# A change to a kernel

A Trainium2 kernel in raw Bass. Each change is traced through the code before it is run; then its result is given, and at the end why.

## The inputs

The reference program's inputs, by name, type and shape:

~~~text
x: float32 [8, 1024, 512]
ctx_1024: float32 [8, 1024, 512]
g_xattn: float32 [1]
g_ffn: float32 [1]
L0_xattn_w_q: float32 [512, 512]
L0_xattn_w_k: float32 [512, 512]
L0_xattn_w_v: float32 [512, 512]
L0_ffn_W1: float32 [2048, 512]
L0_ffn_b1: float32 [2048]
L0_ffn_W2: float32 [512, 2048]
L0_ffn_b2: float32 [512]
~~~

## The kernel

This version passes the check below. Parts that the changes do not touch are left out, as marked.

~~~python
from contextlib import ExitStack
import math
import concourse.bass as bass
from concourse import mybir
ALU = mybir.AluOpType
ACT = mybir.ActivationFunctionType
AX = mybir.AxisListType
F32 = mybir.dt.float32
F16 = mybir.dt.float16
I32 = mybir.dt.int32
P = 128
HI, LO = 0, 1
PASSES = ((HI, HI), (LO, HI), (HI, LO))
def gated_block(nc, x, ctxT, g_xattn, g_ffn, wqT, wkT, wv, w1T, b1c, w2T, b2, out):
    B, _, NQ, DC, QS = ctxT.shape
    S = NQ * QS
    N, D = x.shape
    FC = b1c.shape[1]
    NT = N // P
    TB = S // P
# ... lines 21 to 38 left out
    with es:
# ... lines 40 to 45 left out
        a_s = sb("a_s", [P, 2, DC, D], F16)
        wv_s = sb("wv_s", [P, 2, DC, D], F16)
        raw = sb("raw", [P, DC * S])
        ctx_s = sb("ctx_s", [P, 2, 2, DC, S], F16)
        tT = sb("tT", [P, 2, 2, DC, 2 * P], F16)
        v_s = sb("v_s", [P, 2, 2, TB, D], F16)
        xnT = sb("xnT", [P, 2, 2, DC, 2 * P], F16)
# ... lines 53 to 56 left out
        p32 = sb("p32", [P, S])
        p_s = sb("p_s", [P, 2, 2, S], F16)
        pT = sb("pT", [P, 2, 2, TB, P], F16)
        w1_s = sb("w1_s", [P, DC, FC * P], F16)
        v_work = sb("v_work", [P, 8192], F16)
        vr = sb("vr", [P, 3, D // 2])
        WR = 2
# ... lines 64 to 70 left out
        ones = sb("ones", [P, P])
# ... lines 72 to 83 left out
        cmax = sb("cmax", [P, NQ + 1])
# ... lines 85 to 91 left out
        wqk_in = ctx_s[:, 1, :, :, :].rearrange("p a c s -> p (a c s)").bitcast(F32) \
            .rearrange("p (w c d) -> p w c d", w=2, c=DC)
        prod_in = v_s[:, 1, :, :, :].rearrange("p a t d -> p (a t d)").bitcast(F32) \
            .rearrange("p (w c d) -> p w c d", w=2, c=DC)
        wv32 = prod_in[:, 0]
        raw_q = raw[:, :].rearrange("p (q c s) -> p q c s", q=NQ, c=DC)
# ... lines 98 to 101 left out
        w2_s = raw[:, :].bitcast(F16).rearrange("p (f d) -> p f d", d=D)
        x2_in = v_work[:, :].bitcast(F32).rearrange("p (t d) -> p t d", d=D)
        yT = [ctx_s[:, g].rearrange("p a c s -> p (a c s)")[:, 0:14 * 4 * P]
# ... lines 105 to 123 left out
        s_ps = ps("s_ps", [P, S])
        e_ps = ps("e_ps", [P, S])
        v_ps = ps("v_ps", [P, D])
# ... lines 127 to 130 left out
        vp_a, vp_b, vp_c = e_ps[:, 0:D // 2], v_ps[:, 0:D // 2], e_ps[:, D:D + D // 2]
        vp_b0 = e_ps[:, D + D // 2:2 * D]
        bank_a, bank_b, bank_c = [v_ps[:, :], o_ps[:, :]], m_ps[:, :], t_ps[:, :, :].rearrange("p a n -> p (a n)")
        x_in = [sem(f"x_in{i}") for i in range(8)]
        ctx_in = [sem(f"ctx_in{q}") for q in range(NQ)]
        w_qk_in = [sem(f"w_qk_in{c}") for c in range(DC)]
# ... lines 137 to 144 left out
        ctx_max, ctx_col, ctx_diag = sem("ctx_max"), sem("ctx_col"), sem("ctx_diag")
# ... lines 146 to 184 left out
        wmx = col(C_ALLW + 2, 2 * DC).rearrange("p (w c) -> p w c", w=2)
        wmp, wbound = col(C_ALLW + 2 + 2 * DC, DC), col(C_ALLW + 2 + 3 * DC)
# ... lines 187 to 193 left out
        PLAIN = 2
        NP = (NT - PLAIN * TB) // 2
        SPLIT_AT, PRE_AT, MAIN_AT, LAST_AT = (TB * (PLAIN - 1) + n for n in (4, 5, 6, 7))
        FIRST_SPLITS = {5: (0,), 6: (1, 2), 7: (3,)}
        def pair(t, at):
            u, odd = divmod(t - at, 2)
            return u if not odd and 0 <= u < NP else None
        def ctx_landed(batch, q):
            return 16 * (batch + 1 - q % 2)
        def pair_at(u):
            b, q = PLAIN + u // NQ, u % NQ
            return b, q, b % 2
        def nth_of(u, n):
            return 3 * u + n
        V11, V22, V21 = 1, 2, 3
        B12_DONE, BD_DONE, B21_DONE = 1, 2, 3
        EARLY_MAX = {2: (1, 0), 3: (1, 2)}
        MAX_AT = {2: (1, (1,)), 3: (1, (3,)), 8: (2, (0, 1)), 10: (2, (2,)), 11: (2, (3,))}
        for b in range(PLAIN + 1, B):
            for q, at in enumerate((-3, -1, 1, 3)):
                MAX_AT[TB * (b - 1) + at] = (b, (q,))
        SCALE_AT = {TB * (b - 1) + 4: b for b in range(1, B)}
        W_PLAN = {**{t: "S" for t in range(TB, 2 * TB)}, **{t: "S" for t in range(2 * TB + 1, 3 * TB + 1)},
                  **{t: "T" for t in (29, 30, 32, 37, 38, 40, 45, 46, 53, 54, 55, 56)}}
        TOTAL_SLOTS = {2 * TB: 0, 3 * TB + 1: 1}
        W_LATE = 4
        LATE_UNIT = {0: (0, 1), 1: (2,), 2: (3,)}
        def w_late_at(j):
            return (p32[:, :], p_s[:, 0].rearrange("p a s -> p (a s)").bitcast(F32),
                    p_s[:, 1].rearrange("p a s -> p (a s)").bitcast(F32))[j % 3]
        W_CHUNKS = [(src, dst, k) for src, dst in ((w1T, w1_s), (w2T, w2_s)) for k in range(DC * FC * P // WCH)]
        W_FIRST = NQ * (B - 1 - PLAIN)
        NW = len(W_CHUNKS)
        W_STEPS = []
        for at, kinds in W_PLAN.items():
            for kind in kinds:
                W_STEPS.append((at, kind, sum(k == kind for _, k, _ in W_STEPS)))
        def w_turn(t, kind):
            return [(m, n) for m, (at, k, n) in enumerate(W_STEPS) if at == t and k == kind]
        def w_dst(n):
            _, dst, k = W_CHUNKS[n]
# ... lines 235 to 240 stand in the diff
            return it * (BODY // 2) * 32 + (s // 2 + 2) * 32
        def turned_before(it, s):
            return it * BODY * 16 + 16 * ((s + LN_LEAD) - (s + LN_LEAD) % 2)
        NU, UG = NG * 4, 4
        ORDER = (0, 2, 1, 3)
        TILE = (0, 2, 1, 3)
        FIRST_Y = NT - 7
        B22, B11, B21, T1, T2, T3, T4 = range(7)
        def rows_at(q):
            n = 0 if q < 2 else 3 if q == 2 else 1 + q % 2
            return rows8[n], rows7[n]
        def x2_at(g, i):
            return x_ring[:, 4 + i] if g % 3 == 2 else x2_in[:, (i, (6, 4, 7, 5)[i])[g % 3]]
        X2_SPARE = ctx_s[:, 0].rearrange("p a c s -> p (a c s)")[:, 14 * 4 * P:16 * 4 * P].bitcast(F32)
        def x2_first(e):
            g, i = e // GT, TILE[e % GT]
            if g:
                return x2_at(g, i)
            return (X2_SPARE, g32[:, 1], x_ring[:, 0], x_ring[:, 1])[e]
        def rows_step(g):
            return 0 if g == 1 else 4 * g - 5
        EARLY = 6
        ROWS_Q0 = {rows_step(g): g for g in range(2, NG)}
        ROWS_Q1 = {0: 1, **{rows_step(g) + 1: g for g in range(2, NG)}}
        BIAS = {2: 0, 4: 1, **{rows_step(g) + 2: g for g in range(2, NG)}}
        def t_bank(s):
            if s == -1:
                return o_ps[:, :].rearrange("p (a n) -> p a n", a=2)
            if s == 0:
                return e_ps[:, 0:D].rearrange("p (a n) -> p a n", a=2)
            return t_ps[:, :, :]
        def o_bank(last, s):
            return e_ps[:, 0:D] if last and s == BODY else o_ps[:, :]
        def v_diagonal(par, a, q):
            return v_s[:, par, a, 2 * q:2 * q + 2].rearrange("p t (h n) -> p (t h) n", h=2)[:, 0:4:3]
        block = es.enter_context(nc.Block())
        @block.sync
        def _(sp):
            def load_x(tile):
                sp.dma_start(x_ring[:, tile], x_tiles[tile]).then_inc(x_in[tile], 16)
            for c in range(DC):
                sp.dma_start(wqk_in[:, 0, c], wqT[:, c]).then_inc(w_qk_in[c], 16)
                if c == 0:
                    load_x(0)
            for t in range(2, 4):
                load_x(t)
            def load_ctx(batch, q):
# ... lines 288 to 290 left out
                sp.dma_start(raw_q[:, q], ctx_batches[batch][:, q]).then_inc(ctx_in[q], 16)
            def load_weights(m):
                if m >= WR:
                    _, kind, n = W_STEPS[m - WR]
                    sp.wait_ge(w_summed if kind == "S" else w_ternary, n + 1)
                src, _, k = W_CHUNKS[W_STEPS[m][2]]
                sp.dma_start(w_in[:, m % WR], src[:, k * WCH:(k + 1) * WCH]).then_inc(w_loaded[m % WR], 16)
            def load_late(j):
# ... lines 299 to 306 left out
                src, _, k = W_CHUNKS[n]
# ... lines 308 to 326 left out
            def turn_row(it, s, last=False):
                t = it * BODY + s
                k = t + XT_LEAD
                if s + XT_LEAD >= 4:
                    sp.wait_ge(t_mm, k - 2)
                    sp.sem_inc(turn_free, 1)
                pr, q = ((s + XT_LEAD) // 2) % 2, (s + XT_LEAD) % 2
                turn(k, s % 2, xnT[:, pr, :, :, q * P:(q + 1) * P])
# ... lines 335 to 346 left out
            def slot(it, s, last=False):
                t = it * BODY + s
                if t > 1 and (not last or t + XT_LEAD < NT):
                    turn_row(it, s, last)
                if not last or t + 6 < NT:
                    sp.wait_ge(x2_stored[(s + 6) % 8], it * (BODY // 8) * 16 + ((s - 2) // 8 + 2) * 16)
                    sp.dma_start(x_ring[:, (s + 6) % 8], x_tiles[t + 6]).then_inc(x_in[(s + 6) % 8], 16)
                u = pair(t, PRE_AT)
                if u is not None and u + NQ < NP:
                    load_ctx(PLAIN + 1 + u // NQ, u % NQ)
                if last and t == NT - 8:
                    sp.wait_ge(s_mm, NT - TB)
                    for i in range(8):
                        sp.wait_ge(x2_stored[i], 2 * 16)
                    load_first(0)
                if last and t in (NT - 7, NT - 6, NT - 5):
                    load_first(t - NT + 8)
                if last and t == NT - 4:
                    sp.wait_ge(sums_split, NP)
                    load_second(0)
                    load_second(2)
                if last and t == NT - 3:
                    sp.wait_ge(vp_mm[3], NP)
                    load_second(1)
                    load_second(3)
                if last and t in (FIRST_Y + 3, FIRST_Y + 5):
                    turn_y((t - FIRST_Y - 3) // 2)
                if not last or t < NT:
                    turn_p(it, s)
                for m, (at, _, _) in enumerate(W_STEPS):
                    if at == t + 1:
                        load_weights(m)
                sp.wait_ge(o_done, t + O0)
                sp.dma_start(out_tiles[t - 1], x_ring[:, (s - 1) % 8]).then_inc(x2_stored[(s - 1) % 8], 16)
                if t == 1:
                    for q in range(NQ):
                        load_ctx(1, q)
                for q in FIRST_SPLITS.get(t - 1, ()):
                    load_ctx(2, q)
            for i in range(8):
                sp.sem_inc(x2_stored[i], 16)
            for r in range(2):
                sp.sem_inc(p_turned[r], 32)
            sp.sem_inc(pv_mm, PV0)
            sp.sem_inc(o_done, O0)
            sp.sem_inc(y_done, GT)
            turn_row(0, -4)
            turn_row(0, -3)
# ... lines 395 to 404 stand in the diff
                for s in range(1, BODY + 1):
                    slot(it, s)
            for s in range(1, BODY + 1):
                slot(TURNS - 1, s, last=True)
            for i in range(8):
                sp.wait_ge(x2_stored[i], 16 * (NT // 8 + 1))
            load_group(2)
            for j in range(3):
                load_late(j)
            for g in range(NG):
                if g and g + 2 < NG:
                    sp.wait_ge(y_done, (g + 1) * GT)
                    load_group(g + 2)
                if g + 1 < NG:
                    if g:
                        sp.wait_ge(h_mm[4], g * UG)
                    else:
                        sp.wait_ge(s_mm, NT)
                    turn_y(2 * g + 2)
                    if g == 0:
                        load_late(3)
                    turn_y(2 * g + 3)
                for i in range(GT):
                    sp.wait_ge(y_done, (g + 1) * GT + i + 1)
                    sp.dma_start(out_tiles[g * GT + i], y_out[:, i]).then_inc(y_stored[i], 16)
            for i in range(4):
                sp.wait_ge(y_stored[i], X2_ALL + 16 * NG)
        @block.gpsimd
        def _(pool):
            g = nc.gpsimd
            g.memset(ones[:, :], 1.0).then_inc(consts, 1)
            g.dma_start(b1_s[:, :], b1c).then_inc(b1_in, 16)
            g.dma_start(col(C_G0), g_xattn.partition_broadcast(P)).then_inc(small_in, 16)
            g.dma_start(col(C_G1), g_ffn.partition_broadcast(P)).then_inc(small_in, 16)
            g.memset(minus_half[:, :], -0.5).then_inc(consts, 1)
            g.memset(cmax[:, :], TINY).then_inc(consts, 1)
            g.memset(ident[:, :], 0.0).then_inc(consts, 1)
            g.memset(causal[:, :], 0.0).then_inc(consts, 1)
            pool.wait_ge(consts, 5)
            g.affine_select(out=ident[:, :], in_=ident[:, :], compare_op=ALU.not_equal, fill=1.0, base=0,
                            pattern=[[-1, P]], channel_multiplier=1).then_inc(consts, 1)
            g.affine_select(out=causal[:, :], in_=causal[:, :], compare_op=ALU.is_ge, fill=NEG, base=0,
# ... lines 447 to 456 left out
            def weight_parts():
                b11, b12 = wv32[:, 0:2, 0:D // 2], wv32[:, 0:2, D // 2:D]
                b21, b22 = wv32[:, 2:4, 0:D // 2], wv32[:, 2:4, D // 2:D]
                pool.wait_ge(w_v_in, 16 * DC)
# ... lines 461 to 466 left out
            def ctx_parts(u):
                b, q, _ = pair_at(u)
                a11, a12 = raw_q[:, q, 0:2, 0:P], raw_q[:, q, 2:4, 0:P]
                a21, a22 = raw_q[:, q, 0:2, P:2 * P], raw_q[:, q, 2:4, P:2 * P]
                pool.wait_ge(ctx_in[q], ctx_landed(b, q))
# ... lines 472 to 564 left out
        def _(act):
            a = nc.scalar
            for c in range(DC):
# ... lines 568 to 570 left out
            for c in range(DC):
                act.dma_start(wv32[:, c], wv[:, c]).then_inc(w_v_in, 16)
            def ctx_upper(batch, par, q):
                act.wait_ge(ctx_scaled, batch + 1)
                cols = slice(q * 2 * P, (q + 1) * 2 * P)
                a.activation(ctx_s[:, par, HI, :, cols], raw_q[:, q], ACT.Copy,
                             scale=csc[:, :]).then_inc(ctx_hi, 1)
# ... lines 578 to 600 left out
            def v12_upper(u):
                _, q, par = pair_at(u)
                act.wait_ge(vp_mm[3], u + 1)
                a.activation(v_s[:, par, HI, 2 * q, D // 2:D], vp_a, ACT.Copy, scale=V_DOWN).then_inc(vb_hi, 1)
            def vd_upper(u):
                _, q, par = pair_at(u)
# ... lines 607 to 609 left out
            def v21_upper(u):
                _, q, par = pair_at(u)
                act.wait_ge(vb_sum, nth_of(u, V21))
                a.activation(v_s[:, par, HI, 2 * q + 1, 0:D // 2], vr[:, 2], ACT.Copy, scale=V_DOWN).then_inc(vb_hi, 1)
            def softmax(it, s):
# ... lines 615 to 619 left out
                a.activation(p32[:, 0:w], s_ps[:, 0:w], ACT.Exp, bias=ebias[:, r:r + 1],
                             scale=esc[:, (s // TB) % 2:(s // TB) % 2 + 1],
                             accum_out=rowsum[:, r:r + 1]).then_inc(p_exp, 1)
# ... lines 623 to 625 left out
            def sum_weight(m, n):
                act.wait_ge(w_loaded[m % WR], 16 * (m // WR + 1))
                a.activation(w_junk(n), w_in[:, m % WR], ACT.Abs, accum_out=wsum[:, n:n + 1]).then_inc(w_summed, 1)
# ... lines 629 to 639 left out
            def v_upper(it, s):
                j, par = (s + 1) % TB, ((s + 1) // TB) % 2
                act.wait_ge(v_mm, it * BODY + s + 2)
                a.activation(v_s[:, par, HI, j], v_ps[:, :], ACT.Copy, scale=V_DOWN).then_inc(v_hi, 1)
            def slot(it, s, last=False):
# ... lines 645 to 658 left out
                    v_first(pre)
                if tail is not None:
                    v21_upper(tail)
                if not last or t + LN_LEAD < NT:
                    rows_upper(it, s)
                for q in FIRST_SPLITS.get(t, ()):
                    ctx_upper(1, 1, q)
                if t == 4:
                    weight_parts_upper()
                if t + 1 < PLAIN * TB:
                    v_upper(it, s)
                if t == 1:
                    ctx_upper(0, 0, 3)
                if pre == 0:
                    v_first(pre)
                if main is not None:
                    v12_upper(main)
                    vd_upper(main)
                if split is not None:
                    b, q, par = pair_at(split)
                    ctx_upper(b, par, q)
                for m, n in w_turn(t, "S"):
                    sum_weight(m, n)
                if last and t in (FIRST_Y + 2, FIRST_Y + 4):
                    y_upper((t - FIRST_Y) // 2 - 1)
            def unit_copy(U):
                act.wait_ge(h_mm[1], U + 1)
                a.activation(rr[:, R1], bank_a[U % 2], ACT.Copy).then_inc(r1_out, 1)
            def y_upper(q):
                r8, r7 = rows_at(q)
                act.wait_ge(y_comb, 4 * q + 4)
                if q == 1:
                    act.wait_ge(y_turned[0], 16)
                if q == 2:
                    for i in range(2):
                        act.wait_ge(x_turned[i], 16 * NT)
                if q >= 4:
                    act.wait_ge(y_turned[q % 2], 16 * (q // 2))
                a.activation(r7[:, HI].rearrange("p o n -> p (o n)"), r8[:, 1:8].rearrange("p o n -> p (o n)"),
                             ACT.Copy).then_inc(y_hi, 1)
            def wv_bound():
                act.wait_ge(w_v_in, 16 * DC)
# ... lines 701 to 708 stand in the diff
            rows_upper(0, -4)
            wv_bound()
            act.wait_ge(a_scaled, 1)
            for m in range(DC):
                act.wait_ge(a_mm, m + 1)
                a.activation(a_s[:, HI, m], a_ps[m], ACT.Copy, scale=col(C_SA)).then_inc(a_hi, 1)
                if m == 1:
                    rows_upper(0, -3)
            ctx_bound(0)
            rows_upper(0, -2)
# ... lines 719 to 729 stand in the diff
            slot(0, 0)
            ctx_upper(0, 0, 2)
            for it in range(TURNS - 1):
                for s in range(1, BODY + 1):
                    slot(it, s)
            for s in range(1, BODY + 1):
                slot(TURNS - 1, s, last=True)
            def gelu(U, n, j, half, src):
                f = U % UG * 4 + j
                a.activation(g32n[:, j, half * 2 * P:(half + 1) * 2 * P], src, ACT.Gelu, bias=b1_s[:, f:f + 1],
                             scale=1.0 / YN).then_inc(g_act, 1)
            def upper(U, n, needs):
                j = ORDER[n]
                act.wait_ge(g_act, 8 * U + needs)
                a.activation(g_s[:, U % 2, j, HI], g32n[:, j], ACT.Copy, scale=col(C_SG)).then_inc(g_hi, 1)
            def halves(src, p):
                return src[:, p * 2 * P:(p + 1) * 2 * P]
            def unit_top(U):
                if U == 0:
                    act.wait_ge(h_mm[6], U + 1)
                    a.activation(rr[:, R2], bank_a[U % 2], ACT.Copy).then_inc(r2_out, 1)
                act.wait_ge(c11_sum, U + 1)
                if U:
                    act.wait_ge(g_split, 4 * U - 2)
                for p in range(2):
                    gelu(U, p, 2 * p, 0, halves(rr[:, R1], p))
                if U:
                    act.wait_ge(h_mm[6], U + 1)
                    a.activation(rr[:, R2], bank_a[U % 2], ACT.Copy).then_inc(r2_out, 1)
                act.wait_ge(c12_sum, U + 1)
                for p in range(2):
                    gelu(U, 2 + p, 2 * p, 1, halves(rr[:, R2], p))
                upper(U, 0, 3)
                act.wait_ge(h_mm[7], U + 1)
                a.activation(rr[:, R3], bank_a[U % 2], ACT.Copy).then_inc(r3_out, 1)
                upper(U, 1, 4)
            def unit_end(U):
                act.wait_ge(c22_sum, U + 1)
                if U:
                    act.wait_ge(g_split, 4 * U)
                for p in range(2):
                    gelu(U, 4 + p, 2 * p + 1, 1, halves(rr[:, R3], p))
# ... lines 772 to 791 left out
        def _(dve):
            v = nc.vector
            links = [0]
            def linked(ins):
                links[0] += 1
                ins.then_inc(link, 1)
                dve.wait_ge(link, links[0])
            def power_scale(mx, pw, scale, top):
                linked(v.tensor_scalar(mx, mx, TINY, None, ALU.max))
                linked(v.tensor_scalar(pw.bitcast(I32), mx.bitcast(I32), 0x7F800000, None, ALU.bitwise_and))
                linked(v.reciprocal(scale, pw))
                linked(v.tensor_scalar(scale, scale, top, None, ALU.mult))
            def ctx_lower(batch, par, q):
                dve.wait_ge(ctx_hi, 4 * batch + q + 1)
                cols = slice(q * 2 * P, (q + 1) * 2 * P)
                v.scalar_tensor_tensor(out=ctx_s[:, par, LO, :, cols], in0=raw_q[:, q], scalar=csc[:, :],
                                       in1=ctx_s[:, par, HI, :, cols], op0=ALU.mult,
                                       op1=ALU.subtract).then_inc(ctx_split, 1)
            def weights_max(c):
                dve.wait_ge(w_qk_in[c], 32)
                v.tensor_reduce(wmx[:, :, c], wqk_in[:, :, c], AX.X, ALU.max,
                                apply_absolute_value=True).then_inc(wqk_max, 1)
            def bound_product():
                dve.wait_ge(wqk_max, DC)
                linked(v.tensor_tensor(wmp[:, :], wmx[:, 0], wmx[:, 1], ALU.mult))
                v.tensor_reduce(wbound[:, :], wmp[:, :], AX.X, ALU.add).then_inc(a_bound, 1)
            def scale_product():
                dve.wait_ge(a_bound_all, 1)
                linked(v.tensor_copy(col(C_MA), BOUND))
                power_scale(col(C_MA), col(C_PA), col(C_SA), TOP)
                v.tensor_scalar(col(C_EA), col(C_PA), 1.0 / (XN * T_DOWN * TOP * TOP_V * math.sqrt(D)), None,
                                ALU.mult).then_inc(a_scaled, 1)
            def product_lower():
                for m in range(DC):
                    dve.wait_ge(a_hi, m + 1)
                    v.scalar_tensor_tensor(out=a_s[:, LO, m], in0=a_ps[m], scalar=col(C_SA), in1=a_s[:, HI, m],
                                           op0=ALU.mult, op1=ALU.subtract).then_inc(a_split, 1)
            def wv_max():
                dve.wait_ge(b1_in, 16)
                v.tensor_reduce(col(C_BMAX), b1_s[:, :], AX.X, ALU.max, apply_absolute_value=True).then_inc(wmax, 1)
                dve.wait_ge(wmax, 2)
                for w in range(2):
                    v.tensor_scalar(dg[:, w], ident[:, :], col(C_WMAX + w), None, ALU.mult).then_inc(w_diag, 1)
            def scale_wv():
                dve.wait_ge(wmax_all, 1)
                linked(v.tensor_reduce(col(C_ALLW, 2), MAXES.rearrange("p (w n) -> p w n", w=2), AX.X, ALU.max))
                linked(v.tensor_scalar(col(C_ALLW + 1), col(C_ALLW + 1), float(D), None, ALU.add))
                power_scale(col(C_ALLW, 2), col(C_PW, 2), col(C_SW, 2), TOP_V)
                v.tensor_scalar(col(C_SG), col(C_SG), G_TOP / TOP_V, None, ALU.mult).then_inc(wv_scaled, 1)
            def gates():
                dve.wait_ge(tanh_done, 1)
                linked(v.tensor_scalar(col(C_FW), col(C_PW), col(C_TANH0), 1.0 / (P_UP * V_DOWN * TOP_V * TOP_V),
                                       ALU.mult, ALU.mult))
                linked(v.tensor_scalar(col(C_FG), col(C_PG), col(C_TANH1), 1.0 / G_TOP, ALU.mult, ALU.mult))
                dve.wait_ge(b2_in, 16)
                linked(v.tensor_scalar(b2_row[:, :], b2_row[:, :], col(C_TANH1), None, ALU.mult))
                linked(v.tensor_scalar(fsc[:, 0:1], col(C_FW), col(C_CP), None, ALU.mult))
            def wv_lower():
                dve.wait_ge(wv_hi, 1)
                v.scalar_tensor_tensor(out=wv_s[:, LO], in0=wv32, scalar=col(C_SW), in1=wv_s[:, HI],
                                       op0=ALU.mult, op1=ALU.subtract).then_inc(wv_split, 1)
            def ctx_quarter(batch, q):
# ... lines 854 to 859 stand in the diff
                v.scalar_tensor_tensor(out=wvt[:, LO, k].rearrange("p k c n -> p (k c n)"),
                                       in0=wvt32[:, k].rearrange("p k c n -> p (k c n)"), scalar=col(C_SW),
                                       in1=wvt[:, HI, k].rearrange("p k c n -> p (k c n)"), op0=ALU.mult,
                                       op1=ALU.subtract).then_inc(wvt_split, 1)
            def ctx_parts_lower(u):
                dve.wait_ge(sums_hi, u + 1)
                v.scalar_tensor_tensor(out=ctx_sums[:, LO].rearrange("p k c n -> p (k c n)"),
                                       in0=sums32[:, :].rearrange("p k c n -> p (k c n)"), scalar=csc[:, :],
                                       in1=ctx_sums[:, HI].rearrange("p k c n -> p (k c n)"), op0=ALU.mult,
                                       op1=ALU.subtract).then_inc(sums_split, 1)
            def v11(u):
                dve.wait_ge(vp_mm[2], u + 1)
                dve.wait_ge(vr_out, nth_of(u, 1))
                v.tensor_tensor(vr[:, 0], vr[:, 0], vp_b if u else vp_b0, ALU.add).then_inc(vb_sum, 1)
            def v22(u):
                dve.wait_ge(vp_mm[7], u + 1)
                dve.wait_ge(vr_out, nth_of(u, 3))
                v.tensor_tensor(vr[:, 1], vr[:, 1], vp_c, ALU.add).then_inc(vb_sum, 1)
            def v21(u):
                dve.wait_ge(vp_mm[4], u + 1)
                dve.wait_ge(vr_out, nth_of(u, 2))
                v.tensor_tensor(vr[:, 2], vr[:, 2], vp_c, ALU.add).then_inc(vb_sum, 1)
            def v12_lower(u):
                _, q, par = pair_at(u)
                dve.wait_ge(vb_hi, nth_of(u, B12_DONE))
                v.scalar_tensor_tensor(out=v_s[:, par, LO, 2 * q, D // 2:D], in0=vp_a, scalar=V_DOWN,
                                       in1=v_s[:, par, HI, 2 * q, D // 2:D], op0=ALU.mult,
                                       op1=ALU.subtract).then_inc(vb_split, 1)
            def vd_lower(u):
                _, q, par = pair_at(u)
                dve.wait_ge(vb_hi, nth_of(u, BD_DONE))
                v.scalar_tensor_tensor(out=v_diagonal(par, LO, q), in0=vr[:, 0:2], scalar=V_DOWN,
                                       in1=v_diagonal(par, HI, q), op0=ALU.mult,
                                       op1=ALU.subtract).then_inc(vb_split, 1)
            def v21_lower(u):
                _, q, par = pair_at(u)
                dve.wait_ge(vb_hi, nth_of(u, B21_DONE))
                v.scalar_tensor_tensor(out=v_s[:, par, LO, 2 * q + 1, 0:D // 2], in0=vr[:, 2], scalar=V_DOWN,
                                       in1=v_s[:, par, HI, 2 * q + 1, 0:D // 2], op0=ALU.mult,
                                       op1=ALU.subtract).then_inc(vb_split, 1)
            def ctx_diagonal(batch):
                dve.wait_ge(ctx_max, batch + 1)
                v.tensor_reduce(ccol[:, :], cmax[:, :], AX.X, ALU.max).then_inc(ctx_col, 1)
                dve.wait_ge(ctx_col, batch + 1)
                v.tensor_scalar(dg[:, 0], ident[:, :], ccol[:, :], None, ALU.mult).then_inc(ctx_diag, 1)
            def scale_first_ctx():
                dve.wait_ge(ctx_max_all, 1)
                linked(v.tensor_reduce(col(C_CM), MAXES[:, 0:P], AX.X, ALU.max))
                power_scale(col(C_CM), col(C_CP), col(C_CR), TOP_V)
                v.tensor_copy(csc[:, :], col(C_CR)).then_inc(ctx_scaled, 1)
                linked(v.tensor_scalar(esc[:, 0:1], col(C_EA), col(C_CP), None, ALU.mult))
# ... lines 911 to 920 left out
            def ctx_scale(batch, par, nth):
                dve.wait_ge(ctx_max_all, batch + 1)
                def after(ins, n):
                    ins.then_inc(link, 1)
                    dve.wait_ge(link, nth * 4 + links[0] + n)
                after(v.tensor_reduce(col(C_CM), MAXES[:, 0:P], AX.X, ALU.max), 1)
# ... lines 927 to 933 left out
            def t_lower(it, s):
                pr, h = ((s + T_LEAD) // 2) % 2, s % 2
                dve.wait_ge(t_hi, it * BODY + s + T_LEAD + 1)
                v.scalar_tensor_tensor(out=tT[:, pr, LO, 2 * h:2 * h + 2], in0=t_bank(s), scalar=T_DOWN,
                                       in1=tT[:, pr, HI, 2 * h:2 * h + 2], op0=ALU.mult,
                                       op1=ALU.subtract).then_inc(t_split, 1)
            def v_lower(it, s):
                j, par = (s + 1) % TB, ((s + 1) // TB) % 2
                dve.wait_ge(v_hi, it * BODY + s + 2)
                v.scalar_tensor_tensor(out=v_s[:, par, LO, j], in0=v_ps[:, :], scalar=V_DOWN,
                                       in1=v_s[:, par, HI, j], op0=ALU.mult,
                                       op1=ALU.subtract).then_inc(v_split, 1)
            def first_stats(k):
                dve.wait_ge(x_in[k], 16)
                if k >= 2:
                    dve.wait_ge(xn_ready, k - 1)
                v.bn_stats(bn6[:, k % 2], x_ring[:, k]).then_inc(bn_done, 1)
                dve.wait_ge(bn_done, k + 1)
                ln_variance(k, k % 2)
            def first_rows(k):
                ln_rows(k, k % 2, x_ring[:, k], False)
            def slot(it, s, last=False):
# ... lines 956 to 963 left out
                if live:
# ... lines 965 to 968 left out
                    v.tensor_reduce(negmax[:, r:r + 1], s_ps[:, 0:(i + 1) * P], AX.X, ALU.max,
# ... lines 970 to 990 left out
                if not last or t < NT - T_LEAD:
                    t_lower(it, s)
# ... lines 993 to 1041 left out
                if t in MAX_AT:
                    batch, quarters = MAX_AT[t]
                    for q in quarters:
                        ins = ctx_quarter(batch, q)
                    if quarters[-1] == NQ - 1:
                        ins.then_inc(ctx_max, 1)
# ... lines 1048 to 1057 left out
                if t in TOTAL_SLOTS:
                    w = TOTAL_SLOTS[t]
                    dve.wait_ge(w_summed, (w + 1) * NW // 2)
                    v.tensor_reduce(wtot[:, w:w + 1], wsum[:, w * NW // 2:(w + 1) * NW // 2], AX.X,
# ... lines 1062 to 1129 left out
                                           in1=x2_at(g, i), op0=ALU.mult,
                                           op1=ALU.add).then_inc(y_done, 1)
            def thresholds():
                dve.wait_ge(w_total_all, 2)
                for w, (th, nth) in enumerate(((C_TH1, C_NTH1), (C_TH2, C_NTH2))):
                    v.tensor_scalar(col(th), TOTALS[:, w:w + 1], 0.5 / (D * FC * P), 0.5e-8, ALU.mult,
                                    ALU.max).then_inc(w_thresh, 1)
                    dve.wait_ge(w_thresh, 2 * w + 1)
                    v.tensor_scalar(col(nth), col(th), -1.0, None, ALU.mult).then_inc(w_thresh, 1)
                dve.wait_ge(w_thresh, 4)
            def ternary(m, n, src, loaded, count):
                w = n // (NW // 2)
                th, nth = ((C_TH1, C_NTH1), (C_TH2, C_NTH2))[w]
                if n == 0:
                    thresholds()
                dve.wait_ge(loaded, count)
                if n:
                    dve.wait_ge(w_ternary, n)
                if w:
                    dve.wait_ge(sums_made, 4 * (W_FIRST + (n - NW // 2) // 2 + 1))
                neg = w_neg[:, :]
                if n == NW - W_LATE - 1:
                    neg = w_in[:, (m + 1) % WR].bitcast(F16)[:, 0:WCH]
                if n >= NW - W_LATE:
                    neg = pT[:, 0, 0].rearrange("p j n -> p (j n)")
                v.tensor_scalar(neg, src, col(nth), None, ALU.is_lt).then_inc(w_negs, 1)
                v.tensor_scalar(w_dst(n), src, col(th), None, ALU.is_gt).then_inc(w_negs, 1)
                dve.wait_ge(w_negs, 2 * n + 2)
                v.tensor_tensor(w_dst(n), w_dst(n), neg, ALU.subtract).then_inc(w_ternary, 1)
            weights_max(0)
            first_stats(0)
            weights_max(1)
            first_rows(0)
            first_stats(1)
            weights_max(2)
            first_rows(1)
            weights_max(3)
            bound_product()
            first_stats(2)
            scale_product()
            first_stats(3)
            dve.wait_ge(consts, 7)
# ... lines 1172 to 1183 stand in the diff
            dve.wait_ge(xn_ready, 5)
            slot(0, 0)
            for it in range(TURNS - 1):
                for s in range(1, BODY + 1):
                    slot(it, s)
            for s in range(1, BODY + 1):
                slot(TURNS - 1, s, last=True)
            lower(0, 1)
            for U in range(NU):
                q0, q1 = ROWS_Q0.get(U), ROWS_Q1.get(U)
                if U and U % UG == 0:
                    finish_rows(U // UG - 1)
                if U + 1 < NU:
                    unit_copy(U + 1)
                    unit_first(U + 1)
                lower(U, 2)
                lower(U, 3)
                if q0 is not None:
                    y_stats(q0 * GT)
                if q1 is not None:
                    y_stats(q1 * GT + 2)
                if U + 1 < NU:
                    unit_second(U + 1)
                if q0 is not None:
                    y_stats(q0 * GT + 1)
                if q1 is not None:
                    y_stats(q1 * GT + 3)
                if U + 1 < NU:
                    lower(U + 1, 0)
                if q0 is not None:
                    y_normal(q0 * GT)
                if q1 is not None:
                    y_normal(q1 * GT + 2)
                if U + 1 < NU:
                    lower(U + 1, 1)
                if q0 is not None:
                    y_normal(q0 * GT + 1)
                if q1 is not None:
                    y_normal(q1 * GT + 3)
                if U - 1 in ROWS_Q0:
                    y_lower(2 * ROWS_Q0[U - 1])
                if U - 1 in ROWS_Q1:
# ... lines 1226 to 1230 left out
        def _(pe):
            mm = nc.tensor.matmul
            def product(m, cs):
                for c in cs:
                    pe.wait_ge(w_qk_in[c], 32)
                    last_mm = mm(a_ps[m], wqk_in[:, 0, c, m * P:(m + 1) * P], wqk_in[:, 1, c, :],
                                 start=(c == 0), stop=(c == DC - 1))
                return last_mm
            def unit_product(U, k, first):
                g, bank = U // UG, (bank_a[U % 2], bank_b, bank_c)[(0, 0, 1, 2, 0, 2, 0, 0)[k]]
                row = (None, B11, B21, B22, T4, T1, T2, T3)[k]
                for p in range(2):
                    m = U % UG * 2 + p
                    for a in (HI, LO):
                        for c in range(2):
                            w = (None, w1v[:, 0, c, m, 0], w1v[:, 1, c, m, 0], wS[3][:, c, m], w1v[:, 1, c, m, 1],
                                 wS[0][:, c, m], wS[1][:, c, m], wS[2][:, c, m])[k]
                            last_mm = mm(bank[:, p * 2 * P:(p + 1) * 2 * P], w, yT[g % 2][:, a, row, c, :],
# ... lines 1249 to 1283 left out
            def back(U, n):
# ... lines 1285 to 1289 left out
                for i in range(GT):
# ... lines 1291 to 1294 left out
                    for a in (HI, LO):
                        last_mm = mm(y_ps[i], g_s[:, U % 2, j, a, i * P:(i + 1) * P], w2_s[:, f, :],
# ... lines 1297 to 1300 left out
            def spread_ctx(batch):
                pe.wait_ge(ctx_diag, batch + 1)
                mm(MAXES[:, 0:P], ones[:, :], dg[:, 0], start=True, stop=True).then_inc(ctx_max_all, 1)
            def v_part(u, k):
                b, q, par = pair_at(u)
                def block(i, h):
                    j = 2 * q + i
                    return lambda a, c: ctx_s[:, par, a, 2 * h + c, j * P:(j + 1) * P]
                def part(n):
# ... lines 1310 to 1314 left out
                left, right, bank, first = {
                    1: (block(0, 0), weight(0, 0), vp_a, True),
                    6: (part(1), weight_part(1), vp_a, False),
                    5: (part(0), weight_part(0), vp_a, False),
                    3: (part(3), weight(1, 1), vp_a, False),
                    2: (block(0, 1), weight(1, 0), vp_b if u else vp_b0, True),
                    7: (part(2), weight_part(2), vp_c, True),
                    4: (block(1, 1), weight_part(3), vp_c, False)}[k]
                for n, (ca, va) in enumerate(PASSES):
                    for c in range(2):
                        last_mm = mm(bank, left(ca, c), right(va, c), start=(first and n == 0 and c == 0),
# ... lines 1326 to 1354 left out
            def t_product(it, s):
# ... lines 1356 to 1361 left out
                for dd in range(2):
                    d = 2 * h + dd
                    for n, (xa, aa) in enumerate(PASSES):
                        for c in range(DC):
# ... lines 1366 to 1369 left out
                            last_mm = mm(bank[:, dd], a_s[:, aa, c, d * P:(d + 1) * P], xnT[:, pr, xa, c, :],
                                         start=(n == 0 and c == 0), stop=(n == 2 and c == DC - 1))
                last_mm.then_inc(t_mm, 1)
            def v_product(it, s):
                j, par = (s + 1) % TB, ((s + 1) // TB) % 2
                if s >= 0:
                    pe.wait_ge(ctx_split, it * 8 + (s + 1) // TB * 4 + j // 2 + 1)
                    pe.wait_ge(v_split, it * BODY + s + 1)
                for n, (ca, va) in enumerate(PASSES if s >= 0 else ((HI, HI), (HI, LO), (LO, HI))):
                    if s < 0 and n == 0:
                        pe.wait_ge(wv_hi, 1)
                        pe.wait_ge(ctx_hi, 1)
                    if s < 0 and va == LO:
                        pe.wait_ge(wv_split, 1)
                    if s < 0 and ca == LO:
                        pe.wait_ge(ctx_split, 1)
                    for c in range(DC):
                        last_mm = mm(v_ps[:, :], ctx_s[:, par, ca, c, j * P:(j + 1) * P], wv_s[:, va, c, :],
                                     start=(n == 0 and c == 0), stop=(n == 2 and c == DC - 1))
                last_mm.then_inc(v_mm, 1)
            def slot(it, s, last=False):
# ... lines 1391 to 1395 left out
                if not last or t < NT:
# ... lines 1397 to 1402 left out
                    for lo in range(0, w, 512):
                        hi = min(w, lo + 512)
                        for n, (ta, ca) in enumerate(PASSES):
                            for c in range(DC):
                                last_mm = mm(s_ps[:, lo:hi], tT[:, pr, ta, c, q * P:(q + 1) * P],
                                             ctx_s[:, par, ca, c, lo:hi], start=(n == 0 and c == 0),
                                             stop=(n == 2 and c == DC - 1))
# ... lines 1410 to 1420 left out
                if t == PRE_AT:
                    v_product(it, s)
# ... lines 1423 to 1425 left out
                    unit_second(0)
                    unit_third(0)
                if last and t == NT - 1:
                    unit_first(0)
                if t + 1 < PLAIN * TB and t != PRE_AT:
                    v_product(it, s)
                if t - 1 in TOTAL_SLOTS:
                    w = TOTAL_SLOTS[t - 1]
                    pe.wait_ge(w_total, w + 1)
                    mm(TOTALS[:, w:w + 1], ones[:, :], wtot[:, w:w + 1], start=True, stop=True).then_inc(w_total_all, 1)
                if s >= 1:
                    pe.wait_ge(p_turned[(s - 1) % 2], p_turned_by(it, s - 1))
                    if t <= PLAIN * TB:
                        pe.wait_ge(v_split, t)
                    else:
                        u = (t - 1 - PLAIN * TB) // 2
                        pe.wait_ge(vb_split, nth_of(u, B12_DONE))
                        pe.wait_ge(vb_split, nth_of(u, BD_DONE))
                        if (t - 1) % 2:
                            pe.wait_ge(vb_split, nth_of(u, B21_DONE))
                    if not last or t < NT:
                        pe.wait_ge(o_done, t + O0 - 1)
                    jn, par = (s - 1) % TB, ((s - 1) // TB) % 2
                    for n, (pa, va) in enumerate(PASSES):
                        for j in range(jn + 1):
                            last_mm = mm(o_bank(last, s), pT[:, (s - 1) % 2, pa, j], v_s[:, par, va, j],
                                         start=(n == 0 and j == 0), stop=(n == 2 and j == jn))
                    last_mm.then_inc(pv_mm, 1)
            pe.wait_ge(consts, 1)
            for _ in range(WARM):
                mm(m_ps[:, 0:P], ones[:, :], ones[:, :], start=True, stop=True)
            for c in range(2):
                for m in range(DC):
                    product(m, (c,))
            for m in range(DC):
                product(m, (2, 3)).then_inc(a_mm, 1)
                if m == 0:
                    pe.wait_ge(a_bound, 1)
                    mm(BOUND, ones[:, :], wbound[:, :], start=True, stop=True).then_inc(a_bound_all, 1)
            pe.wait_ge(w_diag, 2)
            mm(MAXES, ones[:, :], dg[:, :, :].rearrange("p w n -> p (w n)"), start=True,
               stop=True).then_inc(wmax_all, 1)
# ... lines 1468 to 1475 stand in the diff
                    slot(it, s)
            for s in range(1, BODY + 1):
                slot(TURNS - 1, s, last=True)
            unit_last(0)
            for U in range(NU):
                more = U + 1 < NU
                if more:
                    unit_first(U + 1)
                back(U, 0)
                if more:
                    unit_second(U + 1)
                back(U, 1)
                if more:
                    unit_third(U + 1)
                back(U, 2)
                if more:
                    unit_last(U + 1)
                back(U, 3)
def kernel(x, ctx_1024, g_xattn, g_ffn, L0_xattn_w_q, L0_xattn_w_k, L0_xattn_w_v, L0_ffn_W1, L0_ffn_b1,
           L0_ffn_W2, L0_ffn_b2):
    import numpy as np
    import concourse.bacc as bacc
    from concourse.bass_utils import run_bass_kernel_spmd
    B, S, D = x.shape
    C = D // P
    def chunks(a):
        return np.ascontiguousarray(a.reshape(a.shape[0] // P, P, -1).transpose(1, 0, 2))
    arrays = {
        "x": np.ascontiguousarray(np.asarray(x).reshape(B * S, D)),
        "ctxT": np.ascontiguousarray(np.asarray(ctx_1024).transpose(0, 2, 1).reshape(B, C, P, 4, S // 4)
                                     .transpose(0, 2, 3, 1, 4)),
        "g_xattn": np.asarray(g_xattn),
        "g_ffn": np.asarray(g_ffn),
        "wqT": chunks(np.asarray(L0_xattn_w_q).T),
        "wkT": chunks(np.asarray(L0_xattn_w_k).T),
        "wv": chunks(np.asarray(L0_xattn_w_v)),
        "w1T": chunks(np.asarray(L0_ffn_W1).T).reshape(P, -1),
        "b1c": np.ascontiguousarray(np.asarray(L0_ffn_b1).reshape(-1, P).T),
        "w2T": chunks(np.asarray(L0_ffn_W2).T).reshape(P, -1),
        "b2": np.asarray(L0_ffn_b2),
    }
    nc = bacc.Bacc("TRN2", target_bir_lowering=False, num_devices=1)
    args = {n: nc.dram_tensor(f"in_{n}", a.shape, mybir.dt.from_np(a.dtype), kind="ExternalInput").ap()
            for n, a in arrays.items()}
    out = nc.dram_tensor("out_y", (B * S, D), F32, kind="ExternalOutput").ap()
    gated_block(nc, *args.values(), out)
    r = run_bass_kernel_spmd(nc, [{f"in_{n}": a for n, a in arrays.items()}], core_ids=[0])
    return r.results[0]["out_y"].reshape(B, S, D)
~~~

## The check

Each version is built for the chip and then run in the instruction-level simulator with its race detector on. The run must end, and the outputs must be finite and agree with the reference within bounds. A version can fail by a data race, a semaphore race, a deadlock, NaN or inf, wrong values, a read of memory that it has not written, or a refusal by the build. The simulator fills memory that was never written with NaN and refuses most reads of bytes that still belong to an earlier tile.

## Change 1, to the kernel above

~~~diff
--- before.py
+++ after.py
@@ -235,6 +235,7 @@
             return dst[:, :, :].rearrange("p a n -> p (a n)")[:, k * WCH:(k + 1) * WCH]
         def w_junk(n):
             return w1_s[:, :].rearrange("p a n -> p (a n)")[:, n % (NW // 2) * WCH:(n % (NW // 2) + 1) * WCH]
+        FILL = 8
         PV0 = 2
         O0 = 1
         def p_turned_by(it, s):
@@ -395,10 +396,12 @@
             for h in range(2):
                 sp.dma_start(raw[:, h * 2 * S:(h + 1) * 2 * S],
                              ctx_batches[0][:, 2 * h:2 * h + 2].rearrange("p q c s -> p (q c s)")).then_inc(ctx_in[2 * h], 16)
-            for t in range(4, 7):
-                load_x(t)
-            for s in range(-2, 1):
-                turn_row(0, s)
+            load_x(4)
+            turn_row(0, -2)
+            turn_row(0, -1)
+            load_x(5)
+            load_x(6)
+            turn_row(0, 0)
             turn_p(0, 0)
             turn_row(0, 1)
             for it in range(TURNS - 1):
@@ -701,8 +704,9 @@
                 a.activation(wv_s[:, HI], wv32, ACT.Abs, accum_out=col(C_WMAX)).then_inc(wmax, 1)
             def ctx_bound(h):
                 act.wait_ge(ctx_in[2 * h], 16)
-                ins = a.activation(ctx_s[:, 0, HI].rearrange("p c s -> p (c s)")[:, h * DC * S // 2:(h + 1) * DC * S // 2],
-                                   raw[:, h * DC * S // 2:(h + 1) * DC * S // 2], ACT.Abs, accum_out=cmax[:, h:h + 1])
+                part = slice(h * DC * S // 2, (2 + h) * DC * S // 4)
+                ins = a.activation(ctx_s[:, 0, HI].rearrange("p c s -> p (c s)")[:, part],
+                                   raw[:, part], ACT.Abs, accum_out=cmax[:, h:h + 1])
                 if h:
                     ins.then_inc(ctx_max, 1)
             rows_upper(0, -5)
@@ -719,11 +723,11 @@
             ctx_bound(1)
             act.wait_ge(wv_scaled, 1)
             a.activation(wv_s[:, HI], wv32, ACT.Copy, scale=col(C_SW)).then_inc(wv_hi, 1)
+            ctx_upper(0, 0, 0)
             t_upper(0, -2)
             t_upper(0, -1)
             act.wait_ge(small_in, 32)
             a.activation(col(C_TANH0, 2), col(C_G0, 2), ACT.Tanh).then_inc(tanh_done, 1)
-            ctx_upper(0, 0, 0)
             ctx_upper(0, 0, 1)
             v_upper(0, -1)
             rows_upper(0, -1)
@@ -854,6 +858,9 @@
                 dve.wait_ge(ctx_in[q], ctx_landed(batch, q))
                 return v.tensor_reduce(cmax[:, q:q + 1], raw[:, q * DC * QS:(q + 1) * DC * QS], AX.X, ALU.max,
                                        apply_absolute_value=True)
+            def first_ctx_max():
+                dve.wait_ge(ctx_in[2], 16)
+                v.tensor_reduce(cmax[:, 2:3], raw[:, 3 * DC * S // 4:DC * S], AX.X, ALU.max, apply_absolute_value=True)
             def weight_parts_lower(h):
                 dve.wait_ge(wvt_hi, 1)
                 k = slice(2 * h, 2 * h + 2)
@@ -1172,12 +1179,13 @@
             wv_max()
             product_lower()
             scale_wv()
+            first_ctx_max()
             ctx_diagonal(0)
-            t_lower(0, -2)
             scale_first_ctx()
-            first_stats(4)
             wv_lower()
             ctx_lower(0, 0, 0)
+            first_stats(4)
+            t_lower(0, -2)
             t_lower(0, -1)
             v_lower(0, -1)
             ctx_lower(0, 0, 1)
@@ -1468,8 +1476,10 @@
             t_product(0, -2)
             t_product(0, -1)
             spread_ctx(0)
+            for _ in range(FILL):
+                mm(v_ps[:, 0:P], ones[:, :], ones[:, :], start=True, stop=True)
+            v_product(0, -1)
             t_product(0, 0)
-            v_product(0, -1)
             slot(0, 0)
             for it in range(TURNS - 1):
                 for s in range(1, BODY + 1):
~~~

### Trace

1. The diff, hunk by hunk.
 - `FILL = 8`: a new Python constant.
 - sync queue: `load_x(5)` and `load_x(6)` move behind `turn_row(0, -2)` and `turn_row(0, -1)`. Touches `x_ring`, `x_in[5]`, `x_in[6]`, `xnT`.
 - `ctx_bound(h)`: the slice ends at `(2 + h) * DC * S // 4`. Touches `ctx_s[:, 0, HI]` as junk, `raw`, `cmax[:, h]`, `ctx_max`.
 - Scalar engine: `ctx_upper(0, 0, 0)` moves before the two `t_upper` calls. Touches `ctx_s`, `ctx_hi`, `t_hi`.
 - New `first_ctx_max()` on the Vector engine: reads `raw`, writes `cmax[:, 2:3]`, waits on `ctx_in[2]`, increments nothing.
 - Vector engine: `first_ctx_max()` is called before `ctx_diagonal(0)`; `t_lower(0, -2)` and `first_stats(4)` move after `ctx_lower(0, 0, 0)`.
 - PE: 8 matmuls into `v_ps[:, 0:P]`; `v_product(0, -1)` now precedes `t_product(0, 0)`.

2. Sync queue. Could a turn wait for something that needs tile 5 or 6? The prologue gives its last statistics to tile 4 (`first_stats(4)`, which waits `x_in[4]`), and `load_x(4)` still comes before the turns. The scalar calls start at `rows_upper(0, -5)` and the turns at `turn_row(0, -4)`. That fits tiles 0 upward on both lists, so turns -2 and -1 need tiles 2 and 3, whose `rows_upper(0, -3)` and `rows_upper(0, -2)` stand ahead of `ctx_bound(1)`. The values of `XT_LEAD` and `LN_LEAD` and the body of `turn` are left out, but nothing printed makes tile 2 or 3 depend on tile 5 or 6. No cycle appears; the loads are only later.

3. Coverage of the maximum. For h=0, `part` is 0 to DC*S/2, as before. For h=1 it is DC*S/2 to 3*DC*S/4, one quarter where there were two. The last quarter, 3*DC*S/4 to DC*S, is read by `first_ctx_max`. Together they cover `raw` once. The second half lands with `ctx_in[2 * h]` for h=1, that is `ctx_in[2]` at 16, which both readers await. Columns 0, 1 and 2 of `cmax` are now written, and column 3 and column 4 keep the `TINY` of the pool memset. `cmax` is `[P, NQ + 1]` with NQ=4, so column 2 is in bounds. The memset is ordered before the vector write by `dve.wait_ge(consts, 7)`. The tensor_reduce form is the one of `ctx_quarter`; its operands are fp32 SBUF and legal.

4. Who orders the write of `cmax[:, 2:3]` with its reader? The writer is
 `v.tensor_reduce(cmax[:, 2:3], raw[:, 3 * DC * S // 4:DC * S], AX.X, ALU.max, apply_absolute_value=True)`
 with no `then_inc`. The next vector call is `ctx_diagonal(0)`:
 `dve.wait_ge(ctx_max, batch + 1)` and then `v.tensor_reduce(ccol[:, :], cmax[:, :], AX.X, ALU.max).then_inc(ctx_col, 1)`.
 The read takes all five columns, column 2 included. For batch 0 the wait is `ctx_max >= 1`. Which increment meets it? In `ctx_bound`, `if h: ins.then_inc(ctx_max, 1)`: the Scalar engine's pass over the third quarter. That says nothing of the vector instruction's completion, and it may already have happened when the vector queue arrives there.

5. Is queue order on the Vector engine enough? The Trainium skill's VectorE page states that the DRAIN between two ops does not make a same-engine read-after-write safe; its measured cases include a `[P,1]` reduce result read stale by the next op, and it asks for a semaphore or an intervening op. Here only a wait stands between, and the sequencer handles that alone. The kernel treats it in the same way elsewhere: `linked` puts a `link` increment and wait after each dependent op, and `ctx_diagonal` itself waits `ctx_col` between its own two ops. In the later batches `if quarters[-1] == NQ - 1: ins.then_inc(ctx_max, 1)` attaches `ctx_max` to the vector reduce itself, so there the same wait does cover the write. For batch 0 it does not. Nothing orders this write with this read.

6. Could an unrelated wait cover it? The lines between are the end of `first_ctx_max` and the first wait of `ctx_diagonal`, both printed in full. The semaphore awaited is fed by an instruction that does not wait on the vector write. So the suspicion stands: an unordered read-after-write on `cmax[:, 2:3]`.

7. Scalar and vector reorder. Does `ctx_upper(0, 0, 0)` earlier form a cycle? It waits `ctx_scaled >= 1`, set in `scale_first_ctx`, which waits `ctx_max_all`, set by `spread_ctx(0)`, which waits `ctx_diag`, set in `ctx_diagonal(0)`. On PE `spread_ctx(0)` follows `t_product(0, -1)`, whose outputs go to `o_ps`, with `t_product(0, -2)` in `t_ps`; the lines 1356 to 1361 with its waits are left out. `t_lower(0, -2)` no longer blocks the vector queue before `scale_first_ctx`, so it cannot wait for a `t_hi` behind `ctx_scaled`. Had it stayed in place, it would have closed a cycle with the moved `ctx_upper`; the move removes it. Then `wv_lower` needs `wv_hi`, issued before `ctx_upper`, and `ctx_lower(0, 0, 0)` needs `ctx_hi >= 1`. `first_stats(4)` needs `x_in[4]` and `xn_ready >= 3`, from rows before it. No cycle.

8. Junk in `ctx_s[:, 0, HI]`. Does the Abs output collide with `ctx_upper(0, 0, 0)`? The latter waits `ctx_scaled`, which descends from `ctx_max`, incremented by the second Abs. Ordered.

9. PE fill. `ones` is awaited by `pe.wait_ge(consts, 1)`. The writes cover 128 fp32 columns of `v_ps`, one bank. If `a_ps` includes `v_ps` (the lines are left out), its readers are the `a_hi` copies and `product_lower`; both precede `ctx_diagonal(0)` in the vector queue, `product_lower` having awaited `a_hi`, and `spread_ctx(0)` waits `ctx_diag` before the fill. `v_product(0, -1)` starts with `start=True` over all of `v_ps` on the same engine, where the PSUM page states writes land in issue order. No reader sees the fill.

10. `v_product(0, -1)` first. It waits `wv_hi`, `ctx_hi >= 1`, `wv_split`, `ctx_split >= 1`; j=0 reads columns 0 to 127, inside quarter 0. None of these waits needs `t_product(0, 0)`. `t_product(0, 0)` writes `e_ps` and may follow. `turn_row(0, 0)` waits on `t_mm` from products -2 and -1, which already ran. Closed.

11. Weighing. The queue moves and the fill close. What remains is the read of `cmax[:, 2:3]` in `ctx_diagonal(0)` after a vector write without an increment; the awaited `ctx_max` belongs to the Scalar engine. That pair is unordered on every schedule, so the race detector is expected to report it early, before any value effect of a stale column matters. The forecast is a data race.

Verdict before the run: it fails with a data race (chance of passing: 8 in 100).

### Result

The version failed with a data race.

~~~text
RaceCondition: Single-core race (core 0)
READ(cmax) without proper synchronization with prior op WRITE(cmax) which is DVE instruction #41, but this READ is only synchronized with DVE instructions through #39.
Prior Instruction I-6143 : DVE TensorReduce wait:S[ctx_in2]>=16 out=[dt.float32@cmax_set+2:[[5, 128], [1, 1]]] in=[dt.float32@raw_set+3072:[[4096, 128], [1, 1024]]] op=AluOpType.max axis=AxisListType.X apply_absolute_value=True 
Current Instruction I-6145 : DVE TensorReduce wait:S[ctx_max]>=1 out=[dt.float32@ccol_set:[[1, 128], [1, 1]]] in=[dt.float32@cmax_set:[[5, 128], [1, 5]]] op=AluOpType.max axis=AxisListType.X  update:S[ctx_col]++1
~~~

## Trying a fix

Step 4 found it: the prior op, I-6143, DVE instruction #41, is `first_ctx_max`; the reader, I-6145, is the `ccol` reduce, synchronized only through #39. Its write needs its own completion increment and wait. `linked` supplies both; another `ctx_max` increment would upset the later batches' counts.

~~~diff
--- before.py
+++ after.py
@@ -861,5 +861,6 @@
             def first_ctx_max():
                 dve.wait_ge(ctx_in[2], 16)
-                v.tensor_reduce(cmax[:, 2:3], raw[:, 3 * DC * S // 4:DC * S], AX.X, ALU.max, apply_absolute_value=True)
+                linked(v.tensor_reduce(cmax[:, 2:3], raw[:, 3 * DC * S // 4:DC * S], AX.X, ALU.max,
+                                       apply_absolute_value=True))
             def weight_parts_lower(h):
                 dve.wait_ge(wvt_hi, 1)
~~~

The Vector queue now waits for the reduce itself before `ctx_diagonal(0)` reads all of `cmax`. The new risk is the `link` count: one more increment raises `links[0]` by one, and the printed wait of `ctx_scale` adds `links[0]`, so it should shift along. `ctx_max` stays unchanged. No cycle arises, since the reduce needs only `ctx_in[2]`. A second race from the reordered prologue, in left-out lines, remains possible but unlikely. Chance of passing: 82 in 100.

The patched version passed the check.

The run confirms that ordering the one write clears the race and that the shifted `link` count and the reordered prologue pass the check; the patched version was not run on a chip. The patch cures the fault and keeps every hunk of the change. It adds only a wait for the completion of the reduce, which that read needs anyway.

## Why change 1 failed

The rule that decides the case comes from the message: the read must be synchronized through the write's own completion or that of a later compute instruction or drain of the same engine. The Trainium skill's VectorE page agrees that queue order alone does not make the next op's read safe. In the kernel before the change no vector reduce wrote `cmax` here; the second Scalar pass covered the whole half, and its `ctx_max` covered its write.

A chip may be harmed: that page measured on trn2 a `[P,1]` reduce result read stale where the next op took it as its per-partition scalar operand; here it is part of a tensor input. This exact pair was not run on a chip. A stale column 2 would hold `TINY` and could make the context scale too large.

The trace in hindsight. Steps 4 to 6 decided it, and they hold.

Step 9 says of the readers of `a_ps` that "both precede `ctx_diagonal(0)` in the vector queue". False: the `a_hi` copies are on the Scalar engine. Only `product_lower` is in the vector queue, and it waits for them.

Step 2 rests on left-out lines, the body of `turn` and the lead constants; the account of `turn_row(0, 0)` in step 10 rests on the same constants. Step 7 rests on the left-out waits of `t_product` and the left-out increments of `xn_ready`, and step 9 on the left-out definition of `a_ps`. The pass of the patched version settles these doubts for the check: it keeps the queue moves, the fill and the reordering. It settles nothing about the chip.

To carry over. When part of a reduction moves to another engine, the one that reads the result included, check that the reader's wait is fed by the completion of that new write or of a later instruction ordered after it, as `ctx_max` on the last quarter's reduce covers the earlier quarters in the later batches. A semaphore raised by the engine that did the work before does not cover it by itself.
